# A change to a kernel

A Trainium2 kernel in raw Bass for eight cores. Each change is traced through the code before it is run; then its result is given, and at the end why.

## The inputs

From the reference program:

~~~python
kernel_name = 'mk_vit_tower_cls_d1_tok_img1024_r4_9a590f'
~~~

The reference program's inputs, by name, type and shape, before any split over the cores:

~~~text
x: float32 [16, 512, 256, 4]
cls_tok: float32 [1, 1, 256]
L0_tok_weight: float32 [256, 4]
L0_tok_weighted_sum: float32 [256, 256]
L0_attn_W_kv_down: float32 [256, 128]
L0_attn_W_k_up: float32 [128, 256]
L0_attn_W_v_up: float32 [128, 256]
L0_attn_W_q: float32 [256, 256]
L0_attn_W_q_rope: float32 [256, 32]
L0_attn_W_k_rope: float32 [128, 32]
L0_attn_W_o: float32 [256, 256]
L0_ffn_w_up: float32 [1024, 256]
L0_ffn_w_down: float32 [256, 1024]
~~~

## The kernel

This version passes the check below. Parts that the changes do not touch are left out, as marked.

~~~python
from contextlib import ExitStack
import concourse.bass as bass
from concourse import mybir
F32 = mybir.dt.float32
F32R = mybir.dt.float32r
BF16 = mybir.dt.bfloat16
ALU = mybir.AluOpType
ACT = mybir.ActivationFunctionType
AX_X = mybir.AxisListType.X
P = 128
LN_EPS = 1e-5
RMS_EPS = 1e-8
MASKED = -1e30
def constant_layout(head_count, tokens):
    widths = {"identity": P, "ones": P, "head_of": 2 * head_count, "causal": P, "fold": 64, "select": 2,
              "powers": 8, "rope": tokens}
    at, first = {}, 0
    for name, width in widths.items():
        at[name] = (first, width)
        first += width
    return at, first
def vit_tower_kernel(nc, x, cls_tok, tok_sum, tok_weight, w_kv_down, w_k_up, w_v_up, w_q,
                     w_q_rope, w_k_rope, w_o, w_ffn_up, w_ffn_down, constants, out):
    B, _, PAIRS, KT, PT = x.shape
    T = PAIRS * PT
    D = cls_tok.shape[2]
    DIN = tok_weight.shape[0]
    DC = w_kv_down.shape[1]
    DR = w_q_rope.shape[1]
    FF = w_ffn_up.shape[1]
    H = 16
    HD = D // H
    TT = T // P
    FT = D // P
    GT = FF // P
    HALF = DR // 2
    GH = 4
    NG = H // GH
    HT = H // FT
    SCALE = float(HD + DR) ** -0.5
    CONTENT = 3 * HD
    ROWS = CONTENT + DR
    CROSS = 2 * DR + 2
    LAG = 4
    VW = HD + 1
    OW = 32
    RING = 2
    G_RING = 4
    WARM = 60
    at, n_const = constant_layout(H, T)
    XU = KT // 2
    GU = GT // 2
    ABS_STEPS = 4
    TERNARY_WIDTH = FF // 2
    TERNARY_STEPS = FT * FF // TERNARY_WIDTH
    WEIGHTS = 2
    S_AT = {0: (0, 3 * P), 2: (0, 0), 3: (1, 0), 1: (2, 0)}
    PT_AT = {0: (0, 0), 1: (1, 0), 3: (1, 3 * P), 2: (2, 0)}
    DIAGONAL = ((0, 1), (3, 2))
    S_ORDER = (2, 0, 3, 1)
    PT_UNITS = (512, 512, 256)
    PW = sum(PT_UNITS)
    P_RING = GH + 1
    ctx = ExitStack()
    with ctx:
        def sb(name, shape, dt=F32):
            return ctx.enter_context(nc.sbuf_tensor(name, shape, dt))
        def sem(name):
            return ctx.enter_context(nc.semaphore(name))
        bank = [ctx.enter_context(nc.psum_tensor(f"bank{n}", [P, 512], F32)) for n in range(8)]
        const = sb("const", [P, n_const])
        def table(name):
            first, width = at[name]
            return const[:, first:first + width]
        ident = table("identity")
        ones = table("ones")
        powers = table("powers").rearrange("p (k i) -> p k i", k=2)
        ident_b = sb("ident_b", [P, P], BF16)
        causal_b = sb("causal_b", [P, P], BF16)
        tok_hi = sb("tok_hi", [P, KT, D], F32R)
        tok_lo = sb("tok_lo", [P, KT, D], F32R)
        widths = {"kv_down": FT * DC, "k_up": D, "v_up": D, "q": FT * D, "o": FT * D,
                  "rot_q": FT * P, "rot_k": P}
        w_at, n_w = {}, 0
        for name, width in widths.items():
            w_at[name] = n_w
            n_w += width
        w_hi = sb("w_hi", [P, n_w], F32R)
        w_lo = sb("w_lo", [P, n_w], F32R)
        up_T = sb("up_T", [P, FT, FF], F32R)
        down_T = sb("down_T", [P, GT, D], F32R)
        k0_both = sb("k0_both", [P, FT, 2, H], F32R)
        k0_rope = sb("k0_rope", [P, H])
        v0_all = sb("v0_all", [P, D])
        def weight(half, name, tile, width, first, count):
            a = w_at[name] + tile * width + first
            return half[:, a:a + count]
        x_in = sb("x_in", [P, XU, 2, PT])
        xT_hi = sb("xT_hi", [P, RING, T], F32R)
        xT_lo = sb("xT_lo", [P, RING, T], F32R)
        xT_halves = (xT_hi, xT_lo)
        h = sb("h", [P, B, TT, D])
        xn = sb("xn", [P, TT, D])
        xn_next = sb("xn_next", [P, TT, D])
        fT_hi = sb("fT_hi", [P, FT, T], F32R)
        fT_lo = sb("fT_lo", [P, FT, T], F32R)
        kept = tok_lo[:, :, :].rearrange("p k n -> p (k n)").rearrange("p (c f n) -> p c f n", c=2, n=T)
        ffn_in = [(kept[:, 0], kept[:, 1]), (fT_hi, fT_lo)]
        latent = sb("latent", [P, 2, T], F32R)
        cT_hi, cT_lo = latent[:, 0, :], latent[:, 1, :]
        qk = sb("qk", [P, 2, 2, FT, T], F32R)
        q_stack = sb("q_stack", [P, 2 * GH, T], F32R)
        k_stack = sb("k_stack", [P, 2 * GH, T], F32R)
        prod = sb("prod", [P, T])
        rope = sb("rope", [2 * DR, 2, T], F32R)
        free_rows = tok_hi[:, :, :].rearrange("p k n -> p (k n)").rearrange("p (s n) -> p s n", n=T)
        q_cross = [sb("q_cross", [P, 2, T], F32R), free_rows[:, 0:2, :]]
        k_cross = [sb("k_cross", [P, 2, T], F32R), free_rows[:, 2:4, :]]
        v = sb("v", [P, 2, TT, H * VW + OW - VW])
        below_width = WEIGHTS * TERNARY_WIDTH // 4
        probs_room = sb("probs_room", [P, P_RING * PW + below_width])
        probs_T = probs_room[:, 0:P_RING * PW].rearrange("p (s n) -> p s n", n=PW)
        oT = sb("oT", [P, NG, T])
        g_first = P_RING * PW - 2 * RING * T
        g_sq = probs_room[:, g_first:g_first + RING * T].rearrange("p (s n) -> p s n", n=T)
        g_sb = probs_room[:, g_first + RING * T:g_first + 2 * RING * T].rearrange("p (s n) -> p s n", n=T)
        late_x = probs_room[:, KT * D:KT * D + XU * T].rearrange("p (u j n) -> p u j n", u=XU, j=2)
        g_halves = qk[:, :, :, :, :].rearrange("p w a t n -> p (w a t) n")
        g_hi = g_halves[:, 0:G_RING, :]
        g_lo = g_halves[:, G_RING:2 * G_RING, :]
        g_acc = prod
        stats = sb("stats", [P, TT, 6])
        moments = sb("moments", [P, TT, 2])
        stats_next = sb("stats_next", [P, TT, 6])
        moments_next = sb("moments_next", [P, TT, 2])
        col = sb("col", [P, 2, TT])
        base = sb("base", [P, 2, TT])
        root = sb("root", [P, 2, TT])
        base_next = sb("base_next", [P, 1, TT])
        root_next = sb("root_next", [P, 1, TT])
        neg_s0 = sb("neg_s0", [P, 2, TT, H])
        row_max = sb("row_max", [P, 2, TT])
        shift = sb("shift", [P, TT, H], F32R)
        p0 = sb("p0", [P, TT, H])
        denom = sb("denom", [P, TT, H])
        recip = sb("recip", [P, TT, H])
        o_flat = oT[:, :, :].rearrange("p g n -> p (g n)")
        sum_T = o_flat[:, 0:FT * D].rearrange("p (t n) -> p t n", n=D)
        weight_all = o_flat[:, FT * D:FT * D + DIN * D].rearrange("p (d n) -> p d n", n=D)
        tok_prod = probs_room[:, 0:KT * D].rearrange("p (k n) -> p k n", n=D)
        x_flat = x_in[:, :, :, :].rearrange("p u k n -> p (u k n)")
        assert FT * FF == GT * D == XU * T
        p0_v0 = x_flat[:, 0:TT * D].rearrange("p (i n) -> p i n", n=D)
        up_flat = up_T[:, :, :].rearrange("p t n -> p (t n)")
        down_flat = down_T[:, :, :].rearrange("p t n -> p (t n)")
        below = probs_room[:, P_RING * PW:].bitcast(mybir.dt.uint8).rearrange("p (s n) -> p s n", s=2)
        w_raw = v[:, :, :, :].rearrange("p b i n -> p (b i n)")[:, 0:n_w]
        row = sb("row", [1, 2, D])
        cls_x = sb("cls_x", [P, FT, 2], F32R)
        cls_g = sb("cls_g", [P, 2, GT], F32R)
        w_rope_raw = g_sb[:, 0, 0:FT * DR].rearrange("p (t n) -> p t n", n=DR)
        w_rope_k_raw = g_sb[:, 1, 0:DR]
        k_rope_twice = g_sq[:, 0, 0:P]
        warm = g_sq[:, 1, 0:P // 2].bitcast(BF16)
        tiny = table("causal")[:, 0:64]
        abs_sums = tiny[:, 16:16 + WEIGHTS * ABS_STEPS]
        small = table("causal")[:, 64:P]
        cls_base, cls_root, base_ffn, root_ffn, col_ffn = (
            small[:, n * 2 * TT:(n + 1) * 2 * TT].rearrange("p (k i) -> p k i", k=2) for n in range(5))
        cls_stats, cls_moments, cls_scale = small[0:1, 40:46], small[0:1, 46:48], small[0:1, 48:49]
        scratch = nc.dram_tensor("qk_scratch", [B, 2, FT, 3, P, T], F32, kind="Internal").ap()
        s_tok_in = sem("token_weights_loaded")
        s_const = sem("constants_loaded")
        s_rope_table = sem("rope_table_loaded")
        s_cls_in = sem("cls_token_loaded")
        s_rope_weights = sem("rotary_weights_loaded")
        s_weights = sem("attention_weights_loaded")
        s_ffn_in = sem("ffn_weights_loaded")
        s_x = [sem(f"x_place{n}_loaded") for n in range(XU)]
        s_late_x = [sem(f"late_x_place{n}_loaded") for n in range(XU)]
        s_stored = sem("rows_stored")
        s_tok_prod = [sem("tok_product_ready"), sem("tok_product_ready_on_pool")]
        s_tok_hi = sem("tok_hi_ready")
        s_tok_lo = sem("tok_lo_ready")
        s_weight_raw = sem("rotary_weights_ready")
        s_weight_hi = sem("weight_hi_ready")
        s_weight_lo = sem("weight_lo_ready")
        s_tables = sem("mask_tables_ready")
        s_select = sem("select_rows_ready")
        s_warm = sem("warm_up_operand_ready")
        s_ones = sem("value_ones_ready")
        s_abs = sem("abs_sums_ready")
        s_below = sem("below_bound_ready")
        s_bounds = sem("ternary_bounds_ready")
        s_ternary = sem("ternary_step")
        s_cls = sem("cls_operand_ready")
        s_cls_gelu = sem("cls_gelu_ready")
        s_cls_row = sem("cls_row_ready")
        filled = [sem(f"bank{n}_filled") for n in range(8)]
        drained = [sem(f"bank{n}_drained") for n in range(8)]
        s_xT_hi = sem("xT_hi_ready")
        s_xT_lo = sem("xT_lo_ready")
        s_tok_used = sem("xT_used")
        s_xn_a = sem("normed_tokens_ready")
        s_xn_b = sem("normed_attention_ready")
        s_fT_hi = sem("fT_hi_ready")
        s_half = sem("proj_hi_ready")
        s_scratch = [sem(f"scratch{t}_written") for t in range(FT)]
        s_stack = [sem(f"stack_pair{n}_loaded") for n in range(GH)]
        s_cross = sem("cross_rows_loaded")
        s_shift = sem("shift_ready")
        s_masked = sem("probabilities_masked")
        s_pv = sem("values_summed")
        s_p0_in = sem("p0_exponent_ready")
        s_p0 = sem("p0_ready")
        s_p0v0 = sem("p0_v0_ready")
        s_g_split = sem("g_split_ready")
        s_g_sum = sem("g_squares_summed")
        s_g_sq = sem("g_squares_ready")
        s_down = sem("down_used")
        s_out = sem("out_rows_ready")
        s_base = sem("power_base_ready")
        s_root = sem("power_ready")
        s_base_next = sem("next_power_base_ready")
        s_root_next = sem("next_power_ready")
        s_dve = sem("vector_step")
        HALVES = ((0, 0), (1, 0), (0, 1))
        w_half = (w_hi, w_lo)
        out_tiles = out[:, 1:T + 1, :].rearrange("b (i p) n -> b p i n", p=P)
        N_WEIGHTS = 5
        rope_first = at["rope"][0]
        assert B == 2
        SLOTS = 3 * H
        F_CHUNKS, B_CHUNKS, G_CHUNKS = PAIRS * XU + 13 + TT, 2 + 4, PAIRS * GU + 3
        W_CHUNKS, C_CHUNKS, U_CHUNKS, T_CHUNKS = 4, 7, WEIGHTS * (ABS_STEPS + TERNARY_STEPS + 2), 5
        def slots_of(**fillers):
            slots = [""] * (SLOTS + 3 * (LAG + 1))
            for which, at_slots in fillers.items():
                for slot in at_slots:
                    slots[slot] += which
            return slots
        SCHEDULE_0 = "ffcffcffwcffccwfnfnwwfcfnfcfffffffnfnffnffn"
        N_SLOTS = [2, 2, 6, 7, 9, 12, 18, 21, 25, 27, 29, 29, 32, 35, 37, 39, 41, 42]
        U_SLOTS = [[13, 14, 16, 17, 19, 20, 21, 24, 25, 28, 37, 38, 40, 41, 43, 44, 46, 47], [6, 13]]
        B_SLOTS = [[15, 18, 21, 27, 38, 41], [15, 23, 25, 33, 45, 50]]
        SCHEDULE_3 = "tgDgtdgDgdggdDtgdgDdgDgdteDeegeeeteeeee"
        parts = [
            {"front": 0, "schedule": SCHEDULE_0},
            {"attend": 0, "front": 1, "schedule": slots_of(n=N_SLOTS, u=U_SLOTS[0])},
            {"attend": 1, "back": 0, "schedule": slots_of(u=U_SLOTS[1], b=B_SLOTS[0], B=B_SLOTS[1])},
            {"back": 1, "schedule": SCHEDULE_3},
        ]
        text = "".join("".join(part["schedule"]) for part in parts)
        for which, chunks in (("f", F_CHUNKS), ("n", F_CHUNKS), ("b", B_CHUNKS), ("B", B_CHUNKS),
                              ("d", B_CHUNKS), ("D", B_CHUNKS),
                              ("g", G_CHUNKS), ("e", G_CHUNKS), ("w", W_CHUNKS), ("c", C_CHUNKS),
                              ("u", U_CHUNKS), ("t", T_CHUNKS)):
            assert text.count(which) == chunks, which
        EARLY = SCHEDULE_0.count("n")
        na = [sum("attend" in q for q in parts[:k]) for k in range(len(parts) + 1)]
        nf = [sum("front" in q for q in parts[:k]) for k in range(len(parts) + 1)]
        bank_of, fill_of, read_of, before = {}, {}, {}, {}
        fills, reads = [0] * 8, [0] * 8
        def place(unit, n, own_fill=True):
            bank_of[unit], before[unit] = n, reads[n]
            fills[n] += own_fill
            reads[n] += 1
            fill_of[unit], read_of[unit] = fills[n], reads[n]
        SCORES, PROBS, FILLERS, ANY = (0, 1, 6), (2, 3), (4, 5), (0, 1, 2, 3, 4, 5)
        turn = dict.fromkeys((SCORES, PROBS, FILLERS, ANY), 0)
        def place_in_turn(unit, banks):
            place(unit, banks[turn[banks] % len(banks)])
            turn[banks] += 1
        beside_attention = [False]
        def place_filler(unit):
            place_in_turn(unit, FILLERS if beside_attention[0] else ANY)
        def place_half(unit, p):
            if beside_attention[0]:
                place_in_turn(unit, FILLERS)
            else:
                place(unit, 6 + p)
        stack_load, loads = {}, [0] * GH
        def place_stack(k, j):
            loads[j % GH] += (2 if j >= GH else 4) * 16
            stack_load[(k, j)] = loads[j % GH]
        raises, raised = {}, [0]
        def place_raise(*norm):
            raised[0] += 1
            raises[norm] = raised[0]
        counts = {}
        def count_up(semaphore, *unit):
            counts[semaphore] = counts.get(semaphore, 0) + 1
            counts[(semaphore,) + unit] = counts[semaphore]
        def place_back(k, p):
            for i in (2 * p, 2 * p + 1):
                place_filler(("oTok", k, i))
                count_up("p0_v0", k, i)
                count_up("rows", "attended", k, i)
                yield
            place_filler(("fT1", k, p))
            count_up("features", "fT1", k, p)
            yield
            place_filler(("y", k, p))
            place_raise("norm", k, p)
            yield
            for i in (2 * p, 2 * p + 1):
                count_up("rows", "normed", k, i)
            yield
            place_filler(("fT2", k, p))
            count_up("features", "fT2", k, p)
            yield
        def place_ffn(image):
            for m in range(G_CHUNKS):
                if m < PAIRS * GU:
                    place_filler(("g", image, *divmod(m, GU)))
                if m == PAIRS * GU + 1:
                    place_filler(("ss", image, 1))
                    place_raise("ss", image, 1)
                if 2 <= m < PAIRS * GU + 2 and (m - 2) % GU == 0:
                    place_half(("d", image, (m - 2) // GU), (m - 2) // GU)
                if m == GU + 1:
                    place_filler(("ss", image, 0))
                    place_raise("ss", image, 0)
                yield
        def place_front(k):
            for n in range(PAIRS * XU + 1):
                if n and (n - 1) % XU == 0:
                    place_half(("h", k, (n - 1) // XU), (n - 1) // XU)
                yield
            place_filler(("fT0", k, 0))
            count_up("features", "fT0", k, 0)
            yield
            yield
            place_filler(("fT0", k, 1))
            count_up("features", "fT0", k, 1)
            yield
            for unit in (("c", k), ("q", k, 0), ("rot", k), ("k", k, 0), ("rope", k), ("q", k, 1),
                         ("k", k, 1), ("v", k, 0), ("v", k, 1), ("s0", k)):
                place_filler(unit)
                yield
            for _ in range(TT - 1):
                yield
        def place_weights():
            for _ in range(W_CHUNKS):
                yield
        def place_cls():
            yield
            place_raise("cls", 0)
            yield
            for n in range(2):
                place_filler(("cls", n))
                yield
            yield
            for n in range(2, 4):
                place_filler(("cls", n))
                yield
        def place_ternary():
            for w in range(WEIGHTS):
                for n in range(ABS_STEPS + TERNARY_STEPS + 2):
                    if n == ABS_STEPS:
                        place_filler(("total", w))
                    yield
        def place_row():
            place_raise("cls", 1)
            yield
            for n in range(4, 8):
                place_filler(("cls", n))
                if n == 6:
                    place_raise("cls", 2)
                yield
        attended = [k for k, part in enumerate(parts) if "attend" in part]
        def head_at(step):
            if 0 <= step < H * len(attended):
                return attended[step // H], step % H
        def pair_at(step):
            if step % 2 == 1 and head_at(step - 2):
                k, hd = head_at(step - 2)
                return k, hd // 2
        def steps_of(k):
            first = H * attended.index(k)
            return range(first, first + H + (LAG + 1) * (k == attended[-1]))
        def place_attention():
            for step in range(H * len(attended) + LAG):
                head = head_at(step - LAG)
                if head_at(step):
                    place_in_turn(("s", *head_at(step), 0), SCORES)
                if head:
                    place_in_turn(("sT", *head, 0), PROBS)
                if pair_at(step):
                    place_in_turn(("m", *pair_at(step)), SCORES)
                if head_at(step):
                    place_in_turn(("s", *head_at(step), 1), SCORES)
                if head:
                    place_in_turn(("sT", *head, 1), PROBS)
                if head_at(step):
                    place_in_turn(("s", *head_at(step), 2), SCORES)
                if head:
                    place_in_turn(("sT", *head, 2), PROBS)
        fillers = {"f": place_front(0), "n": place_front(1), "b": place_back(2, 0), "B": place_back(2, 1),
                   "d": place_back(3, 0), "D": place_back(3, 1),
                   "g": place_ffn(0), "e": place_ffn(1), "w": place_weights(), "c": place_cls(),
                   "u": place_ternary(), "t": place_row()}
        for k, part in enumerate(parts):
            if k == attended[0]:
                place_attention()
            beside_attention[0] = "attend" in part
            if "attend" in part:
                for g in range(NG):
                    place(("o", k, g), 7, own_fill=False)
                for j in range(GH, H // 2):
                    place_stack(k, j)
            for which in "".join(part["schedule"]):
                next(fillers[which])
            if "front" in part:
                for j in range(GH):
                    place_stack(k + 1, j)
        def full(*unit):
            return filled[bank_of[unit]], fill_of[unit]
        def read(*unit):
            return drained[bank_of[unit]], read_of[unit]
        def of(*unit):
            return bank[bank_of[unit]]
        def weight_part(n):
            return slice(n * n_w // W_CHUNKS, (n + 1) * n_w // W_CHUNKS)
        def ternary_part(n):
            return slice(n * TERNARY_WIDTH, (n + 1) * TERNARY_WIDTH)
        def tokens_done(k, u):
            p, n = divmod(u, XU)
            if n == XU - 1:
                return full("h", k, p)
            return s_tok_used, (PAIRS * nf[k] + p) * (XU - 1) + n + 1
        def down_done(u):
            (image, p), n = divmod(u // GU, PAIRS), u % GU
            if n == GU - 1:
                return full("d", image, p)
            return s_down, (PAIRS * image + p) * (GU - 1) + n + 1
        def squares_summed(u):
            pair, n = divmod(u, GU)
            return s_g_sum, pair * (GU - 1) + max(n, 1)
        def summed_by_pool(image, p):
            return GU - 1 if (image, p) == (B - 1, PAIRS - 1) else GU
        def run_parts(attend, front, back, ffn, weights, cls, ternary, cls_row):
            fillers = {"f": front(0, 0), "n": front(1, 1), "b": back(2, 0, 0), "B": back(2, 0, 1),
                       "d": back(3, 1, 0), "D": back(3, 1, 1), "g": ffn(0),
                       "e": ffn(1), "w": weights(), "c": cls(), "u": ternary(), "t": cls_row()}
            for k, part in enumerate(parts):
                def slots(part=part, k=k):
                    for slot in range(3 * len(steps_of(k))):
                        for which in part["schedule"][slot]:
                            next(fillers[which])
                        yield
                if "attend" in part:
                    s = slots()
                    attend(k, part["attend"], lambda s=s: next(s))
                    for _ in s:
                        pass
                else:
                    for which in part["schedule"]:
                        next(fillers[which])
        def ring_of(k):
            return 2 * RING if k == 0 else RING
        def xT(half, k, u):
            n = u % ring_of(k)
            return xT_halves[half][:, n, :] if n < RING else (q_stack, k_stack)[half][:, GH + n, :]
        def x_unit(k, u):
            return (late_x if k == 0 and u >= XU else x_in)[:, u % XU]
        def x_loaded(k, u):
            if k == 0:
                return (s_late_x if u >= XU else s_x)[u % XU], 16
            return s_x[u % XU], 16 * (2 + u // XU)
        def low_of_x(k, u):
            def unit(half):
                return xT(half, k, u).rearrange("p (j n) -> p j n", j=2)
            return unit(1), x_unit(k, u), unit(0).bitcast(F32)
        with nc.Block() as block:
            @block.sync
            def _(sp):
                def load_x(image, u):
                    p, n = divmod(u, XU)
                    sp.dma_start(x_unit(image, u), x[image, :, p, 2 * n:2 * n + 2, :]
                                 ).then_inc(x_loaded(image, u)[0], 16)
                def x_used(image, u):
                    sp.wait_ge(s_xT_lo, PAIRS * XU * image + u + 1)
                def write_scratch(image, w, t):
                    hi_rows, lo_row = ((0, 3, 2), 1) if w == 0 else ((0, 2, 1), 2)
                    sp.dma_start(
                        scratch[image, w, t, hi_rows[0]:hi_rows[1]:hi_rows[2]].rearrange("r p n -> p r n"),
                        qk[:, w, 0, t, :].bitcast(F32).unsqueeze(1).broadcast_to([P, 2, T])
                        ).then_inc(s_scratch[t], 16)
                    sp.dma_start(scratch[image, w, t, lo_row],
                                 qk[:, w, 1, t, :].bitcast(F32)).then_inc(s_scratch[t], 16)
                def load_stack(image, j):
                    t, first = divmod(2 * j, HT)
                    slot = 2 * (j % GH)
                    for w, stack in ((0, q_stack), (1, k_stack)):
                        rows = scratch[image, w, t].rearrange("r p n -> (r p) n") \
                            .rearrange("(rows j) n -> rows j n", j=HT)
                        sp.dma_start(stack[0:CONTENT, slot:slot + 2, :].bitcast(F32),
                                     rows[:, first:first + 2, :]).then_inc(s_stack[j % GH], 16)
                def load_rope(j):
                    for w, stack in ((0, q_stack), (1, k_stack)):
                        sp.dma_start(
                            stack[CONTENT:ROWS, 2 * j:2 * j + 2, :].bitcast(F32),
                            rope[w * DR:(w + 1) * DR, 0:1, :].bitcast(F32).broadcast_to([DR, 2, T])
                            ).then_inc(s_stack[j], 16)
                def load_cross(image):
                    for w, cross, halves in ((0, q_cross[image], (1, 0)), (1, k_cross[image], (0, 1))):
                        for n, half in enumerate(halves):
                            sp.dma_start(
                                cross[n * DR:(n + 1) * DR, :, :].bitcast(F32),
                                rope[w * DR:(w + 1) * DR, half:half + 1, :].bitcast(F32)
                                .broadcast_to([DR, 2, T])).then_inc(s_cross, 16)
                def project(k, image, t):
                    for w, name in ((0, "q"), (1, "k")):
                        sp.wait_ge(*read(name, k, t))
                        write_scratch(image, w, t)
                def scratch_written(k, t):
                    sp.wait_ge(s_scratch[t], 16 * 4 * (nf[k] + 1))
                def store_rows(p, image):
                    sp.wait_ge(s_out, PAIRS * image + p + 1)
                    sp.dma_start(out_tiles[image, :, 2 * p:2 * p + 2, :],
                                 (xn, xn_next)[image][:, 2 * p:2 * p + 2, :]).then_inc(s_stored, 16)
# ... lines 523 to 525 left out
                def load(dst, src, semaphore):
                    sp.dma_start(dst, src).then_inc(semaphore, 16)
                def raw(name, t, n):
                    return w_raw[:, w_at[name]:w_at[name] + t * n].rearrange("p (t n) -> p t n", n=n)
# ... lines 530 to 538 left out
                def next_pair(k, j):
                    last = j - GH if j >= GH else j + H // 2 - GH
                    sp.wait_ge(*full("sT", k, 2 * last + 1, 2))
# ... lines 542 to 601 left out
            def _(pool):
# ... lines 603 to 608 left out
                def raise_base(base, root, rows, cols, *norm):
                    pool.wait_ge(s_base, raises[norm])
                    nc.gpsimd.tensor_tensor(root[0:rows, :, cols], base[0:rows, :, cols],
                                            powers[0:rows, :, cols], ALU.pow).then_inc(s_root, 1)
# ... lines 613 to 679 left out
                def cls_row():
                    raise_base(cls_base, cls_root, 1, slice(0, 1), "cls", 1)
                    yield
                    yield
                    yield
                    raise_base(cls_base, cls_root, 1, slice(0, 1), "cls", 2)
                    yield
                    yield
                def front(k, image):
                    for n in range(F_CHUNKS):
                        if n in (PAIRS * XU - 2, PAIRS * XU + 1):
                            p = int(n > PAIRS * XU)
                            cols = slice(2 * p, 2 * p + 2)
                            pool.wait_ge(s_base_next, PAIRS * nf[k] + p + 1)
                            nc.gpsimd.tensor_tensor(root_next[:, 0, cols], base_next[:, 0, cols],
                                                    powers[:, 0, cols], ALU.pow).then_inc(s_root_next, 1)
                        if k and EARLY <= n < PAIRS * XU:
                            pool.wait_ge(s_xT_hi, PAIRS * XU * nf[k] + n + 1)
                            nc.gpsimd.tensor_tensor(*low_of_x(k, n), ALU.subtract).then_inc(s_xT_lo, 1)
                        yield
# ... lines 700 to 735 left out
                def copy(dst, src):
                    return nc.scalar.activation(dst, src, ACT.Copy)
                def load(dst, src, semaphore):
                    act.dma_start(dst, src).then_inc(semaphore, 16)
# ... lines 740 to 744 left out
                        def exponentials(u):
                            at, n = step - LAG, PT_UNITS[u]
                            if u == 0 and at >= P_RING:
                                act.wait_ge(s_pv, (at - P_RING) // GH + 1)
                            act.wait_ge(*full("sT", *head, u))
                            nc.scalar.activation(
                                probs_T[:, at % P_RING, 512 * u:512 * u + n], of("sT", *head, u)[:, 0:n], ACT.Exp,
                                scale=SCALE).then_inc(drained[bank_of[("sT", *head, u)]], 1)
# ... lines 753 to 782 left out
                def weights():
                    for n in range(W_CHUNKS):
                        if n == 0:
                            act.wait_ge(s_weight_raw, 1)
                            act.wait_ge(s_weights, 16 * N_WEIGHTS)
                        copy(w_hi[:, weight_part(n)], w_raw[:, weight_part(n)]).then_inc(s_weight_hi, 1)
                        yield
                def cls():
                    while True:
                        yield
                def ternary():
                    while True:
                        yield
                def cls_row():
                    yield
                    yield
                    act.wait_ge(s_cls, 4)
                    nc.scalar.activation(tiny[:, 56:64], tiny[:, 48:56], ACT.Gelu).then_inc(s_cls_gelu, 1)
                    yield
                    yield
                    yield
                def features_hi(k, stage, p, halves=(fT_hi, fT_lo)):
                    act.wait_ge(*full(stage, k, p))
                    copy(halves[0][:, :, p * PT:(p + 1) * PT],
                         of(stage, k, p)[:, :].rearrange("p (f n) -> p f n", f=FT)).then_inc(s_fT_hi, 1)
                def back(k, image, p):
                    yield
                    yield
                    features_hi(k, "fT1", p)
                    yield
                    yield
                    yield
                    features_hi(k, "fT2", p, ffn_in[image])
                    yield
# ... lines 817 to 832 left out
                    def take_h(p):
                        act.wait_ge(*full("h", k, p))
                        copy(h[:, image, 2 * p:2 * p + 2, :].rearrange("p i n -> p (i n)"),
                             of("h", k, p)[:, :]).then_inc(drained[bank_of[("h", k, p)]], 1)
# ... lines 837 to 865 left out
                    def half(name, w, t):
                        act.wait_ge(*full(name, k, t))
                        copy(qk[:, w, 0, t, :], of(name, k, t)[:, :]).then_inc(s_half, 1)
# ... lines 869 to 899 left out
            def _(dve):
                steps = [0]
                def link(ins):
                    steps[0] += 1
                    ins.then_inc(s_dve, 1)
                    dve.wait_ge(s_dve, steps[0])
                def low(dst, src, hi):
                    return nc.vector.tensor_tensor(dst, src, hi.bitcast(F32), ALU.subtract)
# ... lines 908 to 912 left out
                def norm(dst, src, moments, scale, i):
                    return nc.vector.tensor_scalar(dst[:, i, :], src[:, i, :], moments[:, i, 0:1],
                                                   scale[:, i:i + 1], ALU.subtract, ALU.mult)
                def moments_of(tiles, src, stats, moments):
                    for i in tiles:
                        last = nc.vector.bn_stats(stats[:, i, :], src[:, i, :])
                    link(last)
                    for i in tiles:
                        last = nc.vector.bn_aggr(moments[:, i, :], stats[:, i, :])
                    link(last)
                def features_lo(k, stage, p, halves=(fT_hi, fT_lo)):
                    dve.wait_ge(s_fT_hi, counts[("features", stage, k, p)])
                    cols = slice(p * PT, (p + 1) * PT)
                    low(halves[1][:, :, cols], of(stage, k, p)[:, :].rearrange("p (f n) -> p f n", f=FT),
                        halves[0][:, :, cols]).then_inc(drained[bank_of[(stage, k, p)]], 1)
                def raise_row(values, *norm):
                    for n, (value, eps) in enumerate(values):
                        last = nc.vector.tensor_scalar(cls_base[0:1, n, 0:1], value, eps, None, ALU.add)
                    last.then_inc(s_base, 1)
                    dve.wait_ge(s_root, raises[norm])
# ... lines 933 to 945 left out
                def take(n, dst, src):
                    dve.wait_ge(*full("cls", n))
                    nc.vector.tensor_copy(dst, src).then_inc(drained[bank_of[("cls", n)]], 1)
                def select_rows(image):
                    for j in range(2):
                        nc.vector.tensor_copy(
                            k_cross[image][2 * DR:CROSS, j, :],
                            table("select")[2 * DR:CROSS, j:j + 1].broadcast_to([2, T])).then_inc(s_select, 1)
                def weights():
                    while True:
                        yield
# ... lines 957 to 1058 left out
                def p0_exponent(k, image):
                    dve.wait_ge(s_shift, H * (na[k] + 1))
                    nc.vector.tensor_tensor(denom[:, :, :], shift[:, :, :].bitcast(F32),
                                            neg_s0[:, image, :, :], ALU.subtract).then_inc(s_p0_in, 1)
# ... lines 1063 to 1173 left out
                def front(k, image):
                    done = PAIRS * XU * nf[k]
                    def moments_next_of(p):
                        tiles = slice(2 * p, 2 * p + 2)
                        dve.wait_ge(*read("h", k, p))
                        moments_of((2 * p, 2 * p + 1), h[:, image], stats_next, moments_next)
                        nc.vector.tensor_scalar(base_next[:, 0, tiles], moments_next[:, tiles, 1], 1.0,
                                                LN_EPS, ALU.mult, ALU.add).then_inc(s_base_next, 1)
                    def norm_next(p):
                        dve.wait_ge(s_root_next, PAIRS * nf[k] + p + 1)
                        for i in (2 * p, 2 * p + 1):
                            norm(xn_next, h[:, image], moments_next, root_next[:, 0, :], i
                                 ).then_inc(s_xn_a, 1)
                    for u in range(PAIRS * XU):
                        if k == 0 and u < DIN:
                            dve.wait_ge(s_tok_hi, u + 1)
                            low(tok_lo[:, FT * u:FT * (u + 1), :], tok_prod[:, FT * u:FT * (u + 1), :],
                                tok_hi[:, FT * u:FT * (u + 1), :]).then_inc(s_tok_lo, 1)
                        if k == 0 or u < EARLY:
                            dve.wait_ge(s_xT_hi, done + u + 1)
                            nc.vector.tensor_tensor(*low_of_x(k, u), ALU.subtract).then_inc(s_xT_lo, 1)
# ... lines 1195 to 1208 left out
                    def half(unit, dst, src, hi):
                        halves[0] += 1
                        dve.wait_ge(s_half, halves[0])
                        low(dst, src, hi).then_inc(drained[bank_of[unit]], 1)
                    def half_of(name, w, t):
                        half((name, k, t), qk[:, w, 1, t, :], of(name, k, t)[:, :], qk[:, w, 0, t, :])
# ... lines 1215 to 1243 left out
            def _(pe):
                fT = (fT_hi, fT_lo)
                cT = (cT_hi, cT_lo)
                def claim(*unit):
                    if before[unit] > 0:
                        pe.wait_ge(drained[bank_of[unit]], before[unit])
                    return bank[bank_of[unit]]
                def product(dst, pairs, lows=0, lows_ready=()):
                    for n, (lhsT, rhs) in enumerate(pairs):
                        if n == len(pairs) - lows:
                            for ready in lows_ready:
                                pe.wait_ge(*ready)
                        last = nc.tensor.matmul(dst, lhsT, rhs, start=n == 0, stop=n == len(pairs) - 1)
                    return last
                def fill(unit, dst, pairs, *lows):
                    product(dst, pairs, *lows).then_inc(filled[bank_of[unit]], 1)
                def from_features(name, width, first):
                    return [(weight(w_half[a], name, f, width, first, P), fT[c][:, f, :])
                            for a, c in HALVES for f in range(FT)]
                def from_latent(name, first):
                    return [(weight(w_half[a], name, 0, 0, first, P), cT[c]) for a, c in HALVES]
                def transpose_features(k, stage, p, rows, ready, count):
                    dst = claim(stage, k, p)
                    for j in range(2):
                        i = 2 * p + j
                        pe.wait_ge(ready, count(i))
                        for f in range(FT):
                            at_col = f * PT + j * P
                            last = nc.tensor.transpose(dst[:, at_col:at_col + P],
                                                       rows[:, i, f * P:f * P + P], ident)
                    last.then_inc(filled[bank_of[(stage, k, p)]], 1)
# ... lines 1275 to 1291 left out
                def shift_rows(k, m):
                    pe.wait_ge(s_shift, H * na[k] + 2 * m + 2)
                    dst = claim("m", k, m)
                    for i in range(TT):
                        last = nc.tensor.matmul(dst[2 * DR:CROSS, i * P:i * P + P],
                                                shift[:, i, 2 * m:2 * m + 2].bitcast(F32), ident,
                                                start=True, stop=True)
                    last.then_inc(filled[bank_of[("m", k, m)]], 1)
# ... lines 1300 to 1333 left out
                def attend(k, image, slot):
                    for step in steps_of(k):
# ... lines 1336 to 1358 left out
                        slot()
                def raw(name, tile, width, first, count):
                    return weight(w_raw, name, tile, width, first, count)
                one = ones[0:1, 0:1]
                def row_to_columns(n, ready):
                    pe.wait_ge(s_cls, ready)
                    dst = claim("cls", n)
                    for t in range(FT):
                        last = product(dst[:, t:t + 1], [(row[0:1, 1, t * P:t * P + P], one)])
                    last.then_inc(filled[bank_of[("cls", n)]], 1)
                def weights():
                    while True:
                        yield
# ... lines 1372 to 1400 left out
                def ternary():
                    for w in range(WEIGHTS):
                        for _ in range(ABS_STEPS):
                            yield
                        pe.wait_ge(s_abs, (w + 1) * ABS_STEPS)
                        fill(("total", w), claim("total", w)[:, 0:ABS_STEPS],
                             [(ones, abs_sums[:, w * ABS_STEPS:(w + 1) * ABS_STEPS])])
                        for _ in range(TERNARY_STEPS + 2):
                            yield
# ... lines 1410 to 1465 left out
                    def up(p, n):
                        if n == 0:
                            pe.wait_ge(s_fT_hi, counts[("features", "fT2", 2 + image, p)])
                        dst = claim("g", image, p, n)
                        for j in range(2):
                            ft = 2 * n + j
                            last = product(dst[:, j * PT:j * PT + PT],
                                           [(up_T[:, f, ft * P:ft * P + P],
                                             halves[c][:, f, p * PT:p * PT + PT])
                                            for c in range(2) for f in range(FT)],
                                           FT, [read("fT2", 2 + image, p)] if n + j == 0 else ())
                        last.then_inc(filled[bank_of[("g", image, p, n)]], 1)
# ... lines 1478 to 1490 left out
                    def sum_squares(p):
                        first_unit, n = GU * (PAIRS * image + p), summed_by_pool(image, p)
                        pe.wait_ge(*squares_summed(first_unit + n - 1))
                        if n < GU:
                            pe.wait_ge(s_g_sq, first_unit + GU)
                        dst = claim("ss", image, p)
                        for i in range(2):
                            last = product(dst[:, i:i + 1],
                                           [(squares[:, j * PT + i * P:j * PT + i * P + P], ones[:, 0:1])
                                            for squares in (g_acc, g_sq[:, (GU - 1) % RING, :])[:1 + GU - n]
                                            for j in range(2)])
                        last.then_inc(filled[bank_of[("ss", image, p)]], 1)
# ... lines 1503 to 1597 left out
_INS = ["x", "cls_tok", "L0_tok_weighted_sum", "L0_tok_weight", "L0_attn_W_kv_down", "L0_attn_W_k_up",
        "L0_attn_W_v_up", "L0_attn_W_q", "L0_attn_W_q_rope", "L0_attn_W_k_rope", "L0_attn_W_o",
        "L0_ffn_w_up", "L0_ffn_w_down"]
CORES = 8
HEADS = 16
def shape_constants(head_count, tokens, head_dim, rope_dim):
# ... lines 1604 to 1606 left out
    def put(name, value):
        first, n = at[name]
        c[:value.shape[0], first:first + n] = value
# ... lines 1610 to 1626 left out
    put("powers", np.tile(np.repeat(np.float32([-0.5, 0.5]), 4), (P, 1)))
# ... lines 1628 to 1634 left out
def laid_out(name, a, head_dim):
    import numpy as np
    if name == "x":
        b, t, i, d = a.shape
        a = a.reshape(b, t // (2 * P), 2 * P, i // P, P, d).transpose(0, 4, 1, 5, 3, 2)
        a = a.reshape(b, P, t // (2 * P), d * (i // P), 2 * P)
    elif name in ("L0_tok_weighted_sum", "L0_tok_weight", "L0_ffn_w_up", "L0_ffn_w_down"):
        a = a.T
    elif name in ("L0_attn_W_q", "L0_attn_W_k_up"):
        a = a.reshape(a.shape[0], -1, P // head_dim, head_dim).transpose(0, 1, 3, 2).reshape(a.shape)
    return np.ascontiguousarray(a)
def kernel(**inputs):
# ... lines 1647 to 1654 left out
    for name in _INS:
# ... lines 1656 to 1658 left out
        args.append(nc.dram_tensor(f"in_{name}", shape, mybir.dt.from_np(a.dtype), kind="ExternalInput").ap())
    c = shape_constants(HEADS, tokens, head_dim, inputs["L0_attn_W_q_rope"].shape[1])
    arrays["in_constants"] = c
    args.append(nc.dram_tensor("in_constants", c.shape, F32, kind="ExternalInput").ap())
    args.append(nc.dram_tensor("out_0", (share, tokens + 1, dim), F32, kind="ExternalOutput").ap())
# ... lines 1664 to 1668 left out
~~~

## The check

Each version is built for the chip and then run in the instruction-level simulator with its race detector on. The run must end, and the outputs must be finite and agree with the reference within bounds. A version can fail by a data race, a semaphore race, a deadlock, NaN or inf, wrong values, a read of memory that it has not written, or a refusal by the build. The simulator fills memory that was never written with NaN and refuses most reads of bytes that still belong to an earlier tile.

## Change 1, to the kernel above

~~~diff
--- before.py
+++ after.py
@@ -239,9 +239,9 @@
                 for slot in at_slots:
                     slots[slot] += which
             return slots
-        SCHEDULE_0 = "ffcffcffwcffccwfnfnwwfcfnfcfffffffnfnffnffn"
-        N_SLOTS = [2, 2, 6, 7, 9, 12, 18, 21, 25, 27, 29, 29, 32, 35, 37, 39, 41, 42]
-        U_SLOTS = [[13, 14, 16, 17, 19, 20, 21, 24, 25, 28, 37, 38, 40, 41, 43, 44, 46, 47], [6, 13]]
+        SCHEDULE_0 = "ffcffcffwcffccwfnfnwwfcfnfcfffffffnfffnff"
+        N_SLOTS = [1, 3, 5, 6, 8, 9, 12, 15, 19, 22, 25, 27, 29, 30, 32, 35, 37, 39, 41, 42]
+        U_SLOTS = [[13, 14, 16, 17, 19, 20, 21, 24, 25, 28], [0, 1, 3, 4, 6, 7, 9, 10, 12, 13]]
         B_SLOTS = [[15, 18, 21, 27, 38, 41], [15, 23, 25, 33, 45, 50]]
         SCHEDULE_3 = "tgDgtdgDgdggdDtgdgDdgDgdteDeegeeeteeeee"
         parts = [
~~~

### Trace

1. The hunk changes three lines.
   - `SCHEDULE_0` loses two `n`: image 1's front chunks move out of part 0, so `EARLY`, the h bank and the owner of some `s_xT_lo` increments change.
   - `N_SLOTS` grows by two and shifts, changing filler order in banks 4 and 5.
   - `U_SLOTS` moves the second weight's ternary chunks to part 2.

2. Do the build's count assertions hold? The printed ranges fit PT=256, T=512, PAIRS=2, TT=4 and XU=4, so `F_CHUNKS` = 8+13+4 = 25. The new string has 8+2+15 = 25 `f`. It has 5 `n`, and `N_SLOTS` has 20, giving 25. `U_CHUNKS` = 2·(4+4+2) = 20, and the new lists hold 10+10. `w` and `c` lie in the unchanged prefix. The assertions hold, and `EARLY` falls from 7 to 5.

3. Where does image 1's h land? `place_half` is called at chunks 1 and 5. Chunk 1 is in part 0, so `("h",1,0)` takes bank 6 as before. Chunk 5 is now in part 1, where `beside_attention` is true, so `("h",1,1)` takes bank 4 or 5 instead of 7. It stays open over chunks 5 to 8, slots 1, 3, 5 and 6. Could another filler claim its bank meanwhile? The first `total` is the fifth `u`, slot 19, and `fT0` is chunk 9, slot 8. No filler lies between; `first_mm` cannot clear the open sum.

4. Does bank 6 deadlock? `SCORES` is (0, 1, 6), so the third score unit of step 0 waits for `take_h(0)`, now perhaps in part 1. Chunk 4, PE's last for h(1,0), is in part 0. ACT's printed exponentials start at `step - LAG`, so they do not block it in step 0. ACT's exact chunk is in a left-out line. At chunk 5 or 6 it needs only PE work issued by slot 1, so no cycle appears.

5. Do the ternary chunks collide with part 2's `p0_v0` in `x_flat`? The ternary body is left out. Its last chunk remains at slot 13, and the first `b` remains at slot 15. The first `u` remains at slot 13, after tokens chunk 8 at slot 6. `below` lies beyond the `probs_T` slots. Nothing printed fails there.

6. Who writes the low halves for image 1? DVE does `if k == 0 or u < EARLY`, now units 0–4. Pool does `EARLY <= n < PAIRS * XU`, now units 5, 6 and 7 instead of only 7. Both increment `s_xT_lo`. Unit 4 should raise it to 13 and unit 5 to 14.

7. Is Pool's unit 5 held behind DVE's unit 4? Pool waits `pool.wait_ge(s_xT_hi, PAIRS * XU * nf[k] + n + 1)`, value 14, which is ACT's high half of unit 5. With `ring_of(1)` = 2, that place was unit 3's, and its release is `tokens_done(1, 3)` = `full("h", 1, 0)`. That proves low half 3, not 4. The x place 1 reload depends on unit 1 through `x_used`. None of these names unit 4's subtraction. The Trainium architecture page states that engines are independent and ordered only by semaphores.

8. Did the earlier split order its pair, 6 on DVE and 7 on Pool? Pool's chunk 6 waits `s_base_next`, raised by DVE's `moments_next_of(0)`. If DVE issues that at chunk 6 after its subtraction, the increment order is chained before Pool's unit 7; the calling line is left out. In the new split Pool's unit 5 comes at chunk 5, before that power wait, so this chain cannot cover the 4/5 pair.

9. Does anything else order them? Pool's printed front has only powers and subtractions, and its chunks 23 and 24 for image 0 do nothing. The attend bodies and ACT's token lines are partly left out. No printed line supplies the edge. A PE wait for unit 4 at 13 could be met by twelve DVE increments plus Pool's unit 5 increment, with `xT_lo` place 0 unfinished.

10. Units 6 and 7: the high half of 6 waits for tokens of 4, and Pool keeps its own queue order. Only 4 against 5 is exposed.

11. Counts, banks and slot order close. The remaining fault is two engines raising `s_xT_lo` without an order, at the new hand-over. The forecast is a semaphore race, ahead of the consequent race on `xT_lo`; left-out ACT waits could still close it.

Verdict before the run: it fails with a semaphore race (chance of passing: 42 in 100).

### Result

The version failed with a semaphore race.

~~~text
SemaphoreRace: Pool (I-242) increments semaphore 151:xT_lo_ready from 13 to 14 and is not ordered after PE (I-2288)'s wait for it >= 13, which can be met by DVE (I-1094) (incremented it to 13) and also by this update: on hardware the wait may pass after either.
~~~

## Trying a fix

Steps 6 to 9 found this: DVE (I-1094) raises `xT_lo_ready` to 13 for unit 4, and Pool (I-242) raises it to 14 for unit 5, so PE (I-2288) cannot trust 13. Pool has to wait for 13 before subtracting, which leaves the new schedule alone.

~~~diff
--- before.py
+++ after.py
@@ -695,4 +695,5 @@
                                                     powers[:, 0, cols], ALU.pow).then_inc(s_root_next, 1)
                         if k and EARLY <= n < PAIRS * XU:
+                            pool.wait_ge(s_xT_lo, PAIRS * XU * nf[k] + n)
                             pool.wait_ge(s_xT_hi, PAIRS * XU * nf[k] + n + 1)
                             nc.gpsimd.tensor_tensor(*low_of_x(k, n), ALU.subtract).then_inc(s_xT_lo, 1)
~~~

With n = 5 the added wait asks for 8 + 5 = 13, so Pool's increment follows the DVE increment that PE counts. Units 6 and 7 wait for 14 and 15, raised by Pool itself. DVE issues unit 4 in part 0 and needs nothing from Pool's chunk 5, so no cycle appears. No count changes. The moved ternary chunks of the second weight, whose bodies are left out, may still hide a fault. Chance of passing: 77 in 100.

The patched version passed the check.

The run confirms that the wait for 13 closes the reported race without a deadlock; the patched version was not run on a chip. That DVE needs nothing from Pool's chunk 5 rests partly on left-out lines. The patch cures the fault and gives up the overlap of Pool's unit 5 with DVE's unit 4. Whether the waits for 14 and 15 were needed was not tested; a wait only at `n == EARLY` was not tried.

## Why change 1 failed

An increment that a wait for at least a count did not count is safe when it is ordered after the wait, or after the increments that the wait counted. This is settled from the tools' source.

Pool's increment to 14 was ordered after neither PE's wait for 13 nor DVE's increment to 13. Before the change, units 4 and 5 were both on DVE, whose queue the Trainium skill's PSUM page calls strict FIFO.

A chip can be harmed (not run): if Pool finishes first, PE can read place 0 of `xT_lo` before unit 4's low half is there.

The trace in hindsight. The forecast before the first run was right. Steps 2, 6, 7 and 9 decided it and hold.

Step 8 rested on the left-out call of `moments_next_of`, step 7 partly on the left-out x reload, and steps 4 and 5 on left-out bodies. The result settles step 11's doubt: no unseen line ordered the 4/5 pair. The patched version keeps the three schedule lines and passes, so the doubts about h in bank 4 or 5, bank 6 and the ternary chunks close for the simulator.

To carry over. When a schedule edit also feeds a derived constant that splits one counting semaphore's increments between two engines, find the new hand-over unit and check that the second engine's first increment is ordered after the first engine's last one, or else after every wait that counts up to that last one.
